# A change to a kernel

A Trainium2 kernel in raw Bass. Each change is traced through the code before it is run; then its result is given, and at the end why.

## The inputs

From the reference program:

~~~python
kernel_name = 'mk_cond_seq_d2_seqx_r2_886ad0'
~~~

The reference program's inputs, by name, type and shape:

~~~text
x: float32 [8, 512, 512]
cond_2048: float32 [8, 1024]
mask_BxS_ik0: int32 [8, 512]
mask_BxSx1_fk1: float32 [8, 512, 1]
L0_cond_norm_scale: float32 [512]
L0_cond_norm_bias: float32 [512]
L0_cond_Wq: float32 [512, 512]
L0_cond_bq: float32 [512]
L0_cond_Wk: float32 [512, 512]
L0_cond_bk: float32 [512]
L0_cond_Wv: float32 [512, 512]
L0_cond_bv: float32 [512]
L0_cond_film_emb_W: float32 [1024, 1024]
L0_cond_film_emb_b: float32 [1024]
L0_cond_film_norm_scale: float32 [512]
L0_cond_film_norm_bias: float32 [512]
L0_cond_film_out_W: float32 [512, 512]
L0_cond_film_out_b: float32 [512]
L1_cond_ln_w: float32 [512]
L1_cond_ln_b: float32 [512]
L1_cond_Wq: float32 [512, 512]
L1_cond_bq: float32 [512]
L1_cond_Wk: float32 [512, 512]
L1_cond_bk: float32 [512]
L1_cond_Wv: float32 [512, 512]
L1_cond_bv: float32 [512]
L1_cond_W_emb: float32 [1024, 1024]
L1_cond_b_emb: float32 [1024]
L1_cond_ln2_w: float32 [512]
L1_cond_ln2_b: float32 [512]
L1_cond_W_out: float32 [512, 512]
L1_cond_b_out: float32 [512]
~~~

## The kernel

This version passes the check below. Parts that the changes do not touch are left out, as marked.

~~~python
from contextlib import ExitStack
import concourse.bass as bass
from concourse import mybir
F32 = mybir.dt.float32
F32R = mybir.dt.float32r
I32 = mybir.dt.int32
ALU = mybir.AluOpType
ACT = mybir.ActivationFunctionType
AX_X = mybir.AxisListType.X
P = 128
BATCHES, SEQ, DIM, EMB = 8, 512, 512, 1024
TILES = SEQ // P
CHUNKS = DIM // P
EMB_CHUNKS = EMB // P
LAYERS = 2
HEADS = (16, 8)
ITERS = LAYERS * BATCHES
EPS = 1e-5
MASKED_0 = -1e30
MASKED_1 = -1e6
Q, K, V, O = range(4)
SPLIT_ORDER = (K, V, Q, O)
FILM_PARTS = 4
FILM_COLS = 2 * DIM // FILM_PARTS
RAW_PARTS = ([("weights", 0, m) for m in (K, V, Q)] + [("film", 0, n) for n in range(FILM_PARTS)]
             + [("weights", 0, O)] + [("film", 1, n) for n in range(FILM_PARTS)]
             + [("weights", 1, m) for m in SPLIT_ORDER])
VCOLS = P + 2
BCOLS = P + 4
GROUP = 256
PARAMS = 5 * CHUNKS + 2 * CHUNKS
LN_SCALE, LN_BIAS, BK, FILM_SCALE, FILM_BIAS, FILM_EMB_BIAS = (r * CHUNKS for r in range(6))
def build_program(nc, a, out):
    with ExitStack() as ctx:
        def sb(name, shape, dt=F32):
            return ctx.enter_context(nc.sbuf_tensor(name, shape, dt))
        def sem(name):
            return ctx.enter_context(nc.semaphore(name))
        x_mid = nc.dram_tensor("x_between_layers", [BATCHES, SEQ, DIM], F32).ap()
        def rows(ap, b):
            return ap[b, :, :].rearrange("(p t) d -> p t d", t=TILES) if isinstance(b, int) else \
                ap[bass.ds(b, 1), :, :].rearrange("a (p t) d -> (a p) t d", t=TILES)
        source = (a["x"], x_mid)
        target = (x_mid, out)
        w_high = [sb(f"w_high_{n}", [P, CHUNKS, DIM], F32R) for n in "qkvo"]
        w_low = [sb(f"w_low_{n}", [P, CHUNKS, DIM], F32R) for n in "qkvo"]
        raw = sb("raw_weights", [P, 2 * CHUNKS, DIM])
        bias_q = sb("bias_q", [P, DIM])
        bias_v = sb("bias_v", [P, CHUNKS, P])
        bias_o = sb("bias_o", [P, DIM])
        param_in = sb("param_in", [LAYERS * PARAMS, P])
        params = sb("params", [P, LAYERS, PARAMS])
        ident = sb("ident", [P, P])
        ones = sb("ones", [P, P], F32R)
        head_blocks = [sb(f"head_blocks_{n}", [P, P]) for n in range(LAYERS)]
        minus_half = sb("minus_half", [P, TILES])
        masked_in = sb("masked_in", [P, BATCHES, TILES], I32)
        k_mask = sb("k_mask", [P, ITERS, TILES])
        v_mask = sb("v_mask", [P, ITERS, TILES])
        sum_mask = sb("sum_mask", [P, ITERS, TILES])
        film_scale = sb("film_scale", [P, ITERS, CHUNKS])
        film_shift = sb("film_shift", [P, ITERS, CHUNKS])
        x_in = sb("x_in", [P, TILES, DIM])
# ... lines 64 to 85 left out
        y_stats = sb("y_stats", [P, TILES, 6])
# ... lines 87 to 91 left out
        gT_low = sb("gT_low", [P, CHUNKS, SEQ], F32R)
        emb = gate[0:BATCHES, :, :].rearrange("p a n -> p (a n)")
        embT = sb("embT", [P, EMB_CHUNKS, BATCHES])
        psum_t = ctx.enter_context(nc.psum_tensor("psum_t", [P, 2, CHUNKS, P], F32))
        psum_w = ctx.enter_context(nc.psum_tensor("psum_w", [P, 2, DIM], F32))
        psum_k = ctx.enter_context(nc.psum_tensor("psum_k", [P, TILES, DIM], F32))
        quads = psum_k[:, :, :].rearrange("p a (b n) -> p (a b) n", n=GROUP)
        att_turned_psum = psum_k[:, 0, :].rearrange("p (g n) -> p g n", n=P)
        att_psum = quads[:, 0:CHUNKS, :]
        film_psum = psum_t[:, 1, 0, 0:2 * CHUNKS * BATCHES].rearrange("p (c b) -> p c b", b=BATCHES)
        def y_psum_of(t):
            at = CHUNKS * (t % 2)
            return quads[:, at:at + CHUNKS, :]
        params_loaded, params_turned, params_ready = sem("params_loaded"), sem("params_turned"), sem("params_ready")
        masks_loaded, consts_step, masks_step = sem("masks_loaded"), sem("consts_step"), sem("masks_step")
        emb_loaded, emb_silu, emb_turned, embT_ready = (
            sem("emb_loaded"), sem("emb_silu"), sem("emb_turned"), sem("embT_ready"))
        film_used, film_step = sem("film_used"), sem("film_step")
        raw_loaded = [sem("raw_loaded_0"), sem("raw_loaded_1")]
        bias_q_loaded, bias_v_loaded, bias_v_ready, bias_o_loaded = (
            sem("bias_q_loaded"), sem("bias_v_loaded"), sem("bias_v_ready"), sem("bias_o_loaded"))
        w_high_ready, w_low_ready = sem("w_high_ready"), sem("w_low_ready")
        x_tile_loaded = [sem(f"x_tile_loaded_{t}") for t in range(TILES)]
        x_loaded, x_stats_done, x_moments_done, x_scale_done, xn_ready = (
            sem("x_loaded"), sem("x_stats_done"), sem("x_moments_done"), sem("x_scale_done"), sem("xn_ready"))
        xT_psum, xT_ready, xT_high_ready, xT_low_ready = (
            sem("xT_psum"), sem("xT_ready"), sem("xT_high_ready"), sem("xT_low_ready"))
        k_psum, k_max_done, k_max_turned, k_top_step, k_shift_ready, k_shift_spread, k_shift_rows_ready, k_shifted, k_exp_ready = (
            sem("k_psum"), sem("k_max_done"), sem("k_max_turned"), sem("k_top_step"),
            sem("k_shift_ready"), sem("k_shift_spread"), sem("k_shift_rows_ready"), sem("k_shifted"), sem("k_exp_ready"))
        v_psum, v_ready, v_masks_ready = sem("v_psum"), sem("v_ready"), sem("v_masks_ready")
        q_psum, q_biased, q_max_done, q_shifted, q_exp_ready = (
            sem("q_psum"), sem("q_biased"), sem("q_max_done"), sem("q_shifted"), sem("q_exp_ready"))
        att_done, att_step, att_built, att_turned, att_ready = (
            sem("att_done"), sem("att_step"), sem("att_built"), sem("att_turned"), sem("att_ready"))
        qT_psum, qT_ready = sem("qT_psum"), sem("qT_ready")
        y_psum, q_rsum_done, y_ready, y_stats_done, y_moments_done, y_scale_done, yn_ready = (
            sem("y_psum"), sem("q_rsum_done"), sem("y_ready"), sem("y_stats_done"),
            sem("y_moments_done"), sem("y_scale_done"), sem("yn_ready"))
        yT_psum, gate_ready, g_high_ready, g_low_ready = (
            sem("yT_psum"), sem("gate_ready"), sem("g_high_ready"), sem("g_low_ready"))
        o_psum, res_loaded, res_biased, o_added, stored = (
            sem("o_psum"), sem("res_loaded"), sem("res_biased"), sem("o_added"), sem("stored"))
        last_stored = sem("last_stored")
        minus_half_ready, head_blocks_ready = sem("minus_half_ready"), sem("head_blocks_ready")
        waits_passed = sem("waits_passed")
        MASK_STEPS = 6
        HEAD_BLOCK_PIECES = sum(2 + 2 * (h // CHUNKS) for h in HEADS)
        ATT_STEPS = 3 + CHUNKS
        FILM_STEPS = 5
        block = ctx.enter_context(nc.Block())
        def wait_apart(eng, semaphore, value):
            eng.wait_ge(semaphore, value)
            eng.sem_inc(waits_passed, 1)
        def run_iterations(eng, iteration, output_stage):
            for layer in range(LAYERS):
                first, last = layer * BATCHES, layer * BATCHES + BATCHES - 1
                iteration(layer, first, first > 0, True)
                with eng.Fori(first + 1, last) as i:
                    iteration(layer, i, True, True)
                iteration(layer, last, True, last + 1 < ITERS)
            output_stage(LAYERS - 1, ITERS - 1)
        def fixed(i, value):
            return isinstance(i, int) and i == value
        LAST_0, FIRST_1 = BATCHES - 1, BATCHES
        @block.sync
        def _(sp):
            def key(layer, name):
                return a[("L0_cond_", "L1_cond_")[layer] + name]
            def load_raw(n):
                kind, layer, part = RAW_PARTS[n]
                if n >= 2:
                    kind_before = RAW_PARTS[n - 2][0]
                    used = sum(p[0] == kind_before for p in RAW_PARTS[:n - 1])
                    if kind_before == "film":
                        sp.wait_ge(film_used, used)
                    else:
                        sp.wait_ge(w_low_ready, CHUNKS * used)
                slot = raw[:, n % 2 * CHUNKS:(n % 2 + 1) * CHUNKS, :]
                if kind == "film":
                    slot = slot.rearrange("p c (h n) -> p (c h) n", n=FILM_COLS)
                    weights = key(layer, ("film_emb_W", "W_emb")[layer])[:, part * FILM_COLS:(part + 1) * FILM_COLS]
                else:
                    weights = key(layer, NAMES[layer][part])
                sp.dma_start(slot, weights.rearrange("(c p) n -> p c n", p=P)).then_inc(raw_loaded[n % 2], 16)
            def load_x(i, layer):
                if layer:
                    sp.wait_ge(stored, 16 * (i - BATCHES + 1))
                sp.dma_start(x_in[:, :, :], rows(source[layer], i - BATCHES * layer)).then_inc(x_loaded, 16)
            def load_bias(layer, m, to, loaded):
                sp.dma_start(to, key(layer, BIAS_NAMES[layer][m]).partition_broadcast(P)).then_inc(loaded, 16)
            bias_v_row = bias_v[:, :, :].rearrange("p g n -> p (g n)")
            for t in range(TILES):
                sp.dma_start(x_in[:, t, :], rows(source[0], 0)[:, t, :]).then_inc(x_tile_loaded[t], 16)
            load_raw(0)
            for layer in range(LAYERS):
                at = layer * PARAMS
                for name in PARAM_NAMES[layer]:
                    n = a[name].shape[0] // P
                    sp.dma_start(param_in[at:at + n, :], a[name].rearrange("(c p) -> c p", p=P))\
                      .then_inc(params_loaded, 16)
                    at += n
            sp.dma_start(emb, a["cond_2048"]).then_inc(emb_loaded, 16)
            sp.dma_start(masked_in[:, :, :], a["mask_BxS_ik0"].rearrange("b (p t) -> p b t", t=TILES))\
              .then_inc(masks_loaded, 16)
            sp.dma_start(v_mask[:, BATCHES:ITERS, :],
                         a["mask_BxSx1_fk1"].rearrange("b (p t) o -> p b (t o)", t=TILES)).then_inc(masks_loaded, 16)
            load_raw(1)
            load_bias(0, Q, bias_q[:, :], bias_q_loaded)
            load_bias(0, V, bias_v_row, bias_v_loaded)
            load_bias(0, O, bias_o[:, :], bias_o_loaded)
            load_raw(2)
            def iteration(layer, i, with_output, with_next):
                if with_next:
                    sp.wait_ge(xT_psum, CHUNKS * (i + 1))
                    load_x(i + 1, 1 if fixed(i, LAST_0) else layer)
                if fixed(i, 0):
                    for n in range(3, 10):
                        load_raw(n)
                if with_output:
                    load_residual(0 if fixed(i, FIRST_1) else layer, i - 1)
                if fixed(i, LAST_0):
                    for n in range(10, 15):
                        load_raw(n)
                    sp.wait_ge(q_biased, TILES * BATCHES)
                    load_bias(1, Q, bias_q[:, :], bias_q_loaded)
                    sp.wait_ge(att_built, BATCHES)
                    load_bias(1, V, bias_v_row, bias_v_loaded)
                if with_output:
                    store(0 if fixed(i, FIRST_1) else layer, i - 1)
                if fixed(i, FIRST_1):
                    load_raw(15)
                    sp.wait_ge(res_biased, TILES * BATCHES)
                    load_bias(1, O, bias_o[:, :], bias_o_loaded)
            def load_residual(layer, j):
                sp.dma_start(x_res[:, :, :], rows(source[layer], j - BATCHES * layer)).then_inc(res_loaded, 16)
            def store(layer, j):
                sp.wait_ge(o_added, TILES * (j + 1))
                sp.dma_start(rows(target[layer], j - BATCHES * layer), x_res[:, :, :]).then_inc(stored, 16)
                wait_apart(sp, stored, 16 * (j + 1))
            def output_stage(layer, j):
                load_residual(layer, j)
                for t in range(TILES):
                    sp.wait_ge(o_added, TILES * j + t + 1)
                    sp.dma_start(rows(target[layer], j - BATCHES * layer)[:, t, :], x_res[:, t, :])\
                      .then_inc(last_stored, 16)
            run_iterations(sp, iteration, output_stage)
            sp.wait_ge(stored, 16 * (ITERS - 1))
            sp.wait_ge(last_stored, 16 * TILES)
        @block.tensor
        def _(pe):
            def split_product(dst, lhs_high, lhs_low, rhs_high, rhs_low, before=None):
                for c in range(CHUNKS):
                    if before is not None:
                        before(c)
                    for n, (lhs, rhs) in enumerate(((lhs_high, rhs_high), (lhs_high, rhs_low), (lhs_low, rhs_high))):
                        last = pe.matmul(dst, lhs(c), rhs[:, c, :], start=(c == 0 and n == 0),
                                         stop=(c == CHUNKS - 1 and n == 2))
                return last
            def project(dst, t, m, before=None):
                return split_product(dst, lambda c: xT_high[:, c, t * P:(t + 1) * P],
                                     lambda c: xT_low[:, c, t * P:(t + 1) * P], w_high[m], w_low[m], before)
            def weights_split(layer, n):
                pe.wait_ge(w_high_ready, CHUNKS * (4 * layer + n + 1))
                pe.wait_ge(w_low_ready, CHUNKS * (4 * layer + n + 1))
            def film_part(layer, part):
# ... lines 258 to 260 left out
                if part == 0:
                    if layer:
                        pe.wait_ge(gate_ready, CHUNKS * LAST_0)
                    else:
                        pe.wait_ge(xT_ready, CHUNKS)
                for m in range(FILM_COLS // P):
                    for c in range(EMB_CHUNKS):
                        mm = pe.matmul(film_psum[:, part * (FILM_COLS // P) + m, :], weights[:, c, m * P:(m + 1) * P],
                                       embT[:, c, :], start=(c == 0), stop=(c == EMB_CHUNKS - 1))
                mm.then_inc(film_used, 1)
            def turn_x(i, c):
                if c == 0:
                    pe.wait_ge(xn_ready, TILES * (i + 1))
                if c >= 2:
                    pe.wait_ge(xT_ready, CHUNKS * i + c - 1)
                elif fixed(i, 0):
                    pe.wait_ge(params_ready, 1)
                else:
                    pe.wait_ge(qT_ready, TILES * (i - 1) + c + 3)
                for t in range(TILES):
                    mm = pe.transpose(psum_t[:, c % 2, t, :], x_in[:, t, c * P:(c + 1) * P], ident[:, :])
                mm.then_inc(xT_psum, 1)
            def turn_y(j, c):
                if c == 0:
                    pe.wait_ge(yn_ready, TILES * (j + 1))
                if c < 2:
                    pe.wait_ge(xT_ready, CHUNKS * (min(j + 2, ITERS) if isinstance(j, int) else j + 2) - 1 + c)
                else:
                    pe.wait_ge(gate_ready, CHUNKS * j + c - 1)
                for t in range(TILES):
                    mm = pe.transpose(psum_t[:, c % 2, t, :], y[:, t, c * P:(c + 1) * P], ident[:, :])
                mm.then_inc(yT_psum, 1)
            def out_projection(layer, j, t, alone=False):
                def gate_split(c):
                    pe.wait_ge(g_low_ready, CHUNKS * j + c + 1)
                if t == 0:
                    weights_split(layer, 3)
                if t >= 2 or alone:
                    pe.wait_ge(o_added, TILES * j + t - 1)
                else:
                    pe.wait_ge(q_biased, TILES * (j + 1) + t + 3)
                split_product(psum_w[:, t % 2, :], lambda c: gT_high[:, c, t * P:(t + 1) * P],
                              lambda c: gT_low[:, c, t * P:(t + 1) * P], w_high[O], w_low[O],
                              gate_split if t == 0 else None).then_inc(o_psum, 1)
            def output_stage(layer, j):
                for c in range(CHUNKS):
                    turn_y(j, c)
                for t in range(TILES):
                    out_projection(layer, j, t, alone=True)
            pe.wait_ge(params_loaded, 16 * 6 * LAYERS)
            pe.wait_ge(consts_step, 3)
            pe.transpose(psum_t[:, 0, 0, 0:LAYERS * PARAMS], param_in[:, :],
                         ident[0:LAYERS * PARAMS, 0:LAYERS * PARAMS]).then_inc(params_turned, 1)
            for c in range(CHUNKS):
                turn_x(0, c)
                if c == 1:
                    pe.wait_ge(emb_silu, 1)
                    for n in range(EMB_CHUNKS):
                        mm = pe.transpose(psum_w[:, 0, n * BATCHES:(n + 1) * BATCHES],
                                          emb[:, n * P:(n + 1) * P], ident[0:BATCHES, 0:BATCHES])
                    mm.then_inc(emb_turned, 1)
            def iteration(layer, i, with_output, with_next):
                def k_ready(c):
                    if fixed(i, 0):
                        pe.wait_ge(w_low_ready, c + 1)
                    pe.wait_ge(xT_low_ready, CHUNKS * i + c + 1)
                if fixed(i, FIRST_1):
                    weights_split(1, 0)
                for t in range(TILES):
                    if not fixed(i, 0):
                        if t == 0:
                            pe.wait_ge(y_ready, TILES * (i - 1) + 3)
                        if t == 2:
                            pe.wait_ge(y_ready, TILES * i)
                    if with_output and t == 3:
                        turn_y(i - 1, 0)
                        turn_y(i - 1, 1)
                    project(psum_k[:, t, :], t, K, k_ready if t == 0 else None).then_inc(k_psum, 1)
                def v_projection(t):
                    if t >= 2:
                        pe.wait_ge(v_ready, TILES * i + t - 1)
                    project(psum_w[:, t % 2, :], t, V).then_inc(v_psum, 1)
                if fixed(i, layer * BATCHES):
                    weights_split(layer, 1)
                if fixed(i, 0):
                    pe.wait_ge(embT_ready, 1)
                if with_output:
                    turn_y(i - 1, 2)
                    turn_y(i - 1, 3)
                v_projection(0)
                v_projection(1)
                pe.wait_ge(k_max_done, TILES * (i + 1))
                if with_output:
                    pe.wait_ge(gate_ready, CHUNKS * (i - 1) + 3)
                else:
                    pe.wait_ge(xT_ready, CHUNKS * i + 3)
                for c in range(CHUNKS):
                    mm = pe.transpose(psum_t[:, 0, c, :], k_max[:, c * P:(c + 1) * P], ident[:, :])
                mm.then_inc(k_max_turned, 1)
                if fixed(i, LAST_0):
                    film_part(1, 0)
# ... lines 362 to 375 left out
                for t in range(TILES):
                    if t < 2:
                        pe.wait_ge(v_ready, TILES * i + t + 3)
                    else:
                        pe.wait_ge(q_biased, TILES * i + t - 1)
                    project(psum_w[:, t % 2, :], t, Q).then_inc(q_psum, 1)
                    if fixed(i, 0) and t % 2:
                        film_part(0, 1 + t // 2)
# ... lines 384 to 386 left out
                for g in range(CHUNKS):
                    for t in range(TILES):
                        mm = pe.matmul(att_psum[:, g, 0:VCOLS], k_exp[:, t, g * P:(g + 1) * P], v[:, t, g, :],
                                       start=(t == 0), stop=(t == TILES - 1))
                mm.then_inc(att_done, 1)
                if fixed(i, 0):
                    film_part(0, 3)
                def turn_att():
                    pe.wait_ge(att_built, i + 1)
                    for g in range(CHUNKS):
                        mm = pe.transpose(att_turned_psum[:, g, :], att_of[layer][:, g, 0:P], ident[:, :])
                    mm.then_inc(att_turned, 1)
                def turn_q(t):
                    pe.wait_ge(q_exp_ready, TILES * i + t + 1)
                    if t == 0:
                        pe.wait_ge(k_shift_rows_ready, i + 1)
                    elif t == 1:
                        if fixed(i, 0) or fixed(i, LAST_0):
                            pe.wait_ge(film_step, FILM_STEPS * (2 if i else 1))
                        elif with_output:
                            pe.wait_ge(gate_ready, CHUNKS * i)
# ... lines 408 to 411 left out
                    for c in range(CHUNKS):
                        mm = pe.transpose(psum_t[:, t % 2, c, :], q[:, t, c * P:(c + 1) * P], ident[:, :])
                    mm.then_inc(qT_psum, 1)
                def attend(t):
                    pe.wait_ge(qT_ready, TILES * i + t + 1)
                    if t == 0:
                        pe.wait_ge(att_ready, i + 1)
                    if t >= 2:
                        pe.wait_ge(y_ready, TILES * i + t - 1)
                    for g in range(CHUNKS):
                        mm = pe.matmul(y_psum_of(t)[:, g, 0:BCOLS], qT[:, t, g, :], att_of[layer][:, g, :],
                                       start=True, stop=True)
                    mm.then_inc(y_psum, 1)
                out_layer = 0 if fixed(i, FIRST_1) else layer
                if with_output:
# ... lines 427 to 454 left out
        def _(dve):
            def next_x(i):
                if not fixed(i, 0):
                    dve.wait_ge(x_loaded, 16 * i)
                for t in range(TILES):
                    if fixed(i, 0):
                        dve.wait_ge(x_tile_loaded[t], 16)
                    dve.bn_stats(x_stats[:, t, :], x_in[:, t, :]).then_inc(x_stats_done, 1)
                for t in range(TILES):
                    wait_apart(dve, x_stats_done, TILES * i + t + 1)
                    dve.bn_aggr(x_moments[:, t, :], x_stats[:, t, :]).then_inc(x_moments_done, 1)
            def next_xn(i):
                dve.wait_ge(x_scale_done, 2 * (i + 1))
                dve.wait_ge(x_moments_done, TILES * (i + 1))
                for t in range(TILES):
                    dve.tensor_scalar(x_in[:, t, :], x_in[:, t, :], x_moments[:, t, 0:1], x_rstd[:, t:t + 1],
                                      ALU.subtract, ALU.mult).then_inc(xn_ready, 1)
            def split_weights(layer, n):
                m = SPLIT_ORDER[n]
                slot = RAW_PARTS.index(("weights", layer, m)) % 2
                for c in range(CHUNKS):
                    dve.wait_ge(w_high_ready, CHUNKS * (4 * layer + n) + c + 1)
                    dve.tensor_tensor(w_low[m][:, c, :], raw[:, slot * CHUNKS + c, :], w_high[m][:, c, :],
                                      ALU.subtract).then_inc(w_low_ready, 1)
            def v_bias_blocks(layer):
                dve.wait_ge(bias_v_loaded, 16 * (layer + 1))
                dve.wait_ge(head_blocks_ready, HEAD_BLOCK_PIECES)
                dve.tensor_tensor(bias_v[:, :, :], bias_v[:, :, :],
                                  head_blocks[layer][:, :].unsqueeze(1).to_broadcast([P, CHUNKS, P]), ALU.mult)\
                   .then_inc(bias_v_ready, 1)
            dve.memset(minus_half[:, :], -0.5).then_inc(minus_half_ready, 1)
            next_x(0)
            dve.wait_ge(params_turned, 1)
            dve.tensor_copy(params[:, :, :].rearrange("p l r -> p (l r)"),
                            psum_t[:, 0, 0, 0:LAYERS * PARAMS]).then_inc(params_ready, 1)
            next_xn(0)
            split_weights(0, 0)
            dve.wait_ge(emb_turned, 1)
            dve.tensor_copy(embT[:, :, :].rearrange("p c b -> p (c b)"),
                            psum_w[:, 0, 0:EMB_CHUNKS * BATCHES]).then_inc(embT_ready, 1)
            dve.wait_ge(masks_loaded, 32)
            m0, m1 = slice(0, BATCHES), slice(BATCHES, ITERS)
            dve.memset(sum_mask[:, m1, :], 1.0).then_inc(masks_step, 1)
            dve.tensor_scalar(k_mask[:, m0, :], masked_in[:, :, :], 1.0, MASKED_0,
                              ALU.is_equal, ALU.mult).then_inc(masks_step, 1)
            dve.tensor_scalar(v_mask[:, m0, :], masked_in[:, :, :], 1.0, None, ALU.not_equal).then_inc(masks_step, 1)
# ... lines 501 to 510 left out
                def param(r):
                    return params[:, layer, r:r + CHUNKS].unsqueeze(2).to_broadcast([P, CHUNKS, BATCHES])
# ... lines 513 to 524 left out
            def normalise_y(j):
                dve.wait_ge(y_scale_done, 2 * (j + 1))
                dve.wait_ge(y_moments_done, TILES * (j + 1))
                for t in range(TILES):
                    dve.tensor_scalar(y[:, t, :], y[:, t, :], y_moments[:, t, 0:1], y_rstd[:, t:t + 1],
                                      ALU.subtract, ALU.mult).then_inc(yn_ready, 1)
            def split_gate(j, c):
                dve.wait_ge(g_high_ready, CHUNKS * j + c + 1)
                dve.tensor_tensor(gT_low[:, c, :], gate[:, c % 2, :], gT_high[:, c, :], ALU.subtract)\
                   .then_inc(g_low_ready, 1)
            def add_residual(j, t):
                dve.wait_ge(o_psum, TILES * j + t + 1)
                dve.wait_ge(res_biased, TILES * j + t + 1)
                dve.tensor_tensor(x_res[:, t, :], x_res[:, t, :], psum_w[:, t % 2, :], ALU.add).then_inc(o_added, 1)
            def output_stage(layer, j):
                normalise_y(j)
                for c in range(CHUNKS):
                    split_gate(j, c)
                for t in range(TILES):
                    add_residual(j, t)
            def iteration(layer, i, with_output, with_next):
# ... lines 546 to 551 left out
                for t in range(TILES):
                    dve.wait_ge(k_psum, TILES * i + t + 1)
                    mask = k_mask[:, bass.ds(i, 1), t:t + 1].rearrange("p a t -> p (a t)")
                    if t == 0:
                        dve.tensor_scalar(k_max[:, :], psum_k[:, t, :], mask, None, ALU.add).then_inc(k_max_done, 1)
                    else:
                        dve.wait_ge(k_max_done, TILES * i + t)
                        dve.scalar_tensor_tensor(out=k_max[:, :], in0=psum_k[:, t, :], scalar=mask,
                                                 in1=k_max[:, :], op0=ALU.add, op1=ALU.max).then_inc(k_max_done, 1)
                if with_output:
                    for c in range(CHUNKS):
                        split_gate(i - 1, c)
                dve.wait_ge(k_max_turned, i + 1)
                dve.tensor_reduce(k_top[:, 0, :], psum_t[:, 0, :, :], AX_X, ALU.max).then_inc(k_top_step, 1)
                dve.wait_ge(k_top_step, 3 * i + 1)
                dve.tensor_tensor(k_top[:, 1, :], k_top[:, 0, :], params[:, layer, BK:BK + CHUNKS], ALU.add).then_inc(k_top_step, 1)
                dve.wait_ge(k_top_step, 3 * i + 2)
                dve.tensor_tensor(k_top[:, 2, :], params[:, layer, BK:BK + CHUNKS], k_top[:, 1, :], ALU.subtract).then_inc(k_top_step, 1)
                dve.wait_ge(k_top_step, 3 * i + 3)
                dve.tensor_tensor(k_shift[:, :, :], ident[:, :].unsqueeze(1).to_broadcast([P, CHUNKS, P]),
                                  k_top[:, 2, :].unsqueeze(2).to_broadcast([P, CHUNKS, P]), ALU.mult)\
                   .then_inc(k_shift_ready, 1)
# ... lines 574 to 607 left out
                for g in range(CHUNKS):
                    mm = dve.scalar_tensor_tensor(out=att[:, g, 0:P], in0=bias_v[:, g, :],
                                                  scalar=att_scale[:, 1, g:g + 1], in1=att[:, g, 0:P],
                                                  op0=ALU.mult, op1=ALU.add)
                mm.then_inc(att_ready if layer else att_built, 1)
                if fixed(i, 0) or fixed(i, LAST_0):
                    film(1 if i else 0)
# ... lines 615 to 625 left out
                for t in range(TILES):
                    if t == 2 and with_output and with_next:
                        add_residual(i - 1, 3)
                        if fixed(i, LAST_0):
# ... lines 630 to 633 left out
                    dve.reciprocal(rsum, ps[:, :, P:P + per_group]).then_inc(q_rsum_done, 1)
                    dve.wait_ge(q_rsum_done, TILES * i + t + 1)
                    dve.tensor_tensor(
                        y[:, t, :].rearrange("p (g h e) -> p g h e", g=CHUNKS, h=per_group),
                        ps[:, :, 0:P].rearrange("p g (h e) -> p g h e", h=per_group),
                        rsum.unsqueeze(3).to_broadcast([P, CHUNKS, per_group, width]), ALU.mult).then_inc(y_ready, 1)
                for t in range(TILES):
                    dve.wait_ge(y_ready, TILES * i + t + 1)
                    dve.bn_stats(y_stats[:, t, :], y[:, t, :]).then_inc(y_stats_done, 1)
                for t in range(TILES):
                    wait_apart(dve, y_stats_done, TILES * i + t + 1)
                    dve.bn_aggr(y_moments[:, t, :], y_stats[:, t, :]).then_inc(y_moments_done, 1)
                if not with_next:
                    for t in range(1, TILES):
                        add_residual(i - 1, t)
                if fixed(i, 0):
                    split_weights(0, 3)
                if fixed(i, LAST_0):
                    split_weights(1, 2)
                if fixed(i, FIRST_1):
                    split_weights(1, 3)
            run_iterations(dve, iteration, output_stage)
        @block.scalar
        def _(act):
            def split_weights(layer, n):
                m = SPLIT_ORDER[n]
                at = RAW_PARTS.index(("weights", layer, m))
                act.wait_ge(raw_loaded[at % 2], 16 * (at // 2 + 1))
                if layer:
                    act.wait_ge({K: k_psum, V: v_psum, Q: q_psum, O: o_psum}[m], TILES * BATCHES)
                for c in range(CHUNKS):
                    act.copy(w_high[m][:, c, :], raw[:, at % 2 * CHUNKS + c, :]).then_inc(w_high_ready, 1)
            def scale_x(i, layer):
                for c in range(CHUNKS):
                    act.wait_ge(xT_psum, CHUNKS * i + c + 1)
                    if c >= 2:
                        act.wait_ge(xT_low_ready, CHUNKS * i + c - 1)
                    act.activation(xT[:, c % 2, :], psum_t[:, c % 2, :, :].rearrange("p t s -> p (t s)"),
                                   ACT.Identity, scale=params[:, layer, LN_SCALE + c:LN_SCALE + c + 1],
                                   bias=params[:, layer, LN_BIAS + c:LN_BIAS + c + 1]).then_inc(xT_ready, 1)
                    act.wait_ge(xT_ready, CHUNKS * i + c + 1)
                    act.copy(xT_high[:, c, :], xT[:, c % 2, :]).then_inc(xT_high_ready, 1)
            split_weights(0, 0)
            act.wait_ge(emb_loaded, 16)
            act.activation(emb, emb, ACT.Silu).then_inc(emb_silu, 1)
            act.wait_ge(params_ready, 1)
            scale_x(0, 0)
            split_weights(0, 1)
            split_weights(0, 2)
            def activate(j, c):
                act.wait_ge(yT_psum, CHUNKS * j + c + 1)
                if c >= 2:
                    act.wait_ge(g_low_ready, CHUNKS * j + c - 1)
                cond = bass.ds(j, 1)
                act.activation(gate[:, c % 2, :], psum_t[:, c % 2, :, :].rearrange("p t s -> p (t s)"), ACT.Silu,
                               scale=film_scale[:, cond, c:c + 1].rearrange("p a c -> p (a c)"),
                               bias=film_shift[:, cond, c:c + 1].rearrange("p a c -> p (a c)")).then_inc(gate_ready, 1)
                act.wait_ge(gate_ready, CHUNKS * j + c + 1)
                act.copy(gT_high[:, c, :], gate[:, c % 2, :]).then_inc(g_high_ready, 1)
            def output_stage(layer, j):
                for c in range(CHUNKS):
                    activate(j, c)
            def iteration(layer, i, with_output, with_next):
                if with_output:
                    for c in range(CHUNKS):
                        activate(i - 1, c)
                def mask_v(t):
                    act.wait_ge(v_psum, TILES * i + t + 1)
                    act.activation(v[:, t, :, 0:P], psum_w[:, t % 2, :].rearrange("p (g n) -> p g n", g=CHUNKS),
                                   ACT.Copy, scale=v_mask[:, bass.ds(i, 1), t:t + 1].rearrange("p a t -> p (a t)"))\
                       .then_inc(v_ready, 1)
                if fixed(i, 0):
                    act.wait_ge(masks_step, MASK_STEPS)
                mask_v(0)
                mask_v(1)
                mask_v(2)
                act.wait_ge(k_shift_spread, i + 1)
                act.copy(k_shift_rows[:, :], psum_t[:, 0, :, :].rearrange("p c n -> p (c n)"))\
                   .then_inc(k_shift_rows_ready, 1)
                for t in range(TILES):
                    act.wait_ge(k_shifted, TILES * i + t + 1)
                    act.activation(k_exp[:, t, :], k_exp[:, t, :], ACT.Exp,
                                   bias=k_mask[:, bass.ds(i, 1), t:t + 1].rearrange("p a t -> p (a t)"))\
                       .then_inc(k_exp_ready, 1)
                mask_v(3)
                for t in range(TILES):
                    act.wait_ge(q_shifted, TILES * i + t + 1)
                    act.activation(q[:, t, :], q[:, t, :], ACT.Exp).then_inc(q_exp_ready, 1)
                if fixed(i, LAST_0):
                    split_weights(1, 0)
                    split_weights(1, 1)
                for t in range(TILES):
                    act.wait_ge(qT_psum, TILES * i + t + 1)
                    act.copy(qT[:, t, :, :], psum_t[:, t % 2, :, :]).then_inc(qT_ready, 1)
                if with_next:
                    scale_x(i + 1, 1 if fixed(i, LAST_0) else layer)
                if fixed(i, 0):
                    split_weights(0, 3)
                if fixed(i, LAST_0):
                    split_weights(1, 2)
                if fixed(i, FIRST_1):
                    split_weights(1, 3)
            run_iterations(act, iteration, output_stage)
        @block.gpsimd
        def _(pool):
            def scale_of(moments, var, rstd, count, done, i):
                wait_apart(pool, count, TILES * (i + 1))
                pool.tensor_scalar(var[:, :], moments[:, :, 1], EPS, None, ALU.add).then_inc(done, 1)
                pool.wait_ge(done, 2 * i + 1)
                pool.tensor_tensor(rstd[:, :], var[:, :], minus_half[:, :], ALU.pow).then_inc(done, 1)
            def split_x(i):
                for c in range(CHUNKS):
                    pool.wait_ge(xT_high_ready, CHUNKS * i + c + 1)
                    pool.tensor_tensor(xT_low[:, c, :], xT[:, c % 2, :], xT_high[:, c, :], ALU.subtract)\
                        .then_inc(xT_low_ready, 1)
            pool.memset(ident[:, :], 0.0).then_inc(consts_step, 1)
            pool.memset(ones[:, :].bitcast(F32), 1.0).then_inc(consts_step, 1)
            pool.wait_ge(consts_step, 2)
# ... lines 752 to 769 left out
            def bias_residual(j):
                pool.wait_ge(res_loaded, 16 * (j + 1))
                for t in range(TILES):
                    pool.tensor_tensor(x_res[:, t, :], x_res[:, t, :], bias_o[:, :], ALU.add)\
                        .then_inc(res_biased, 1)
            def output_stage(layer, j):
                bias_residual(j)
            def iteration(layer, i, with_output, with_next):
                width = DIM // HEADS[layer]
                if not (isinstance(i, int) and i == 0):
                    pool.wait_ge(att_done, i)
                for n, table in enumerate((sum_mask, v_mask)):
                    row = table[:, bass.ds(i, 1), :].rearrange("p a t -> p (a t)")
                    pool.tensor_copy(v[:, :, :, P + n], row.unsqueeze(2).to_broadcast([P, TILES, CHUNKS]))\
                        .then_inc(v_masks_ready, 1)
                if with_next:
                    scale_of(x_moments, x_var, x_rstd, x_moments_done, x_scale_done, i + 1)
                if with_output:
                    bias_residual(i - 1)
                for t in range(TILES):
                    pool.wait_ge(q_max_done, TILES * i + t + 1)
                    rows_q = q[:, t, :].rearrange("p (h e) -> p h e", e=width)
                    pool.tensor_tensor(rows_q, rows_q, q_max[:, t, 0:HEADS[layer]].unsqueeze(2)
                                       .to_broadcast([P, HEADS[layer], width]), ALU.subtract).then_inc(q_shifted, 1)
                if with_next:
                    split_x(i + 1)
                scale_of(y_moments, y_var, y_rstd, y_moments_done, y_scale_done, i)
                if fixed(i, FIRST_1):
                    pool.wait_ge(bias_o_loaded, 32)
            run_iterations(pool, iteration, output_stage)
NAMES = ({Q: "Wq", K: "Wk", V: "Wv", O: "film_out_W"}, {Q: "Wq", K: "Wk", V: "Wv", O: "W_out"})
BIAS_NAMES = ({Q: "bq", K: "bk", V: "bv", O: "film_out_b"}, {Q: "bq", K: "bk", V: "bv", O: "b_out"})
PARAM_NAMES = (
# ... lines 803 to 806 left out
def kernel(**inputs):
# ... lines 808 to 812 left out
    for name, value in inputs.items():
        value = np.ascontiguousarray(value)
        arrays[f"in_{name}"] = value
        aps[name] = nc.dram_tensor(f"in_{name}", value.shape, mybir.dt.from_np(value.dtype),
                                   kind="ExternalInput").ap()
    out = nc.dram_tensor("out_x", (BATCHES, SEQ, DIM), F32, kind="ExternalOutput").ap()
# ... lines 819 to 822 left out
~~~

## The check

Each version is built for the chip and then run in the instruction-level simulator with its race detector on. The run must end, and the outputs must be finite and agree with the reference within bounds. A version can fail by a data race, a semaphore race, a deadlock, NaN or inf, wrong values, a read of memory that it has not written, or a refusal by the build. The simulator fills memory that was never written with NaN and refuses most reads of bytes that still belong to an earlier tile. The race detector takes semaphore waits and drains, with what follows from them, as order. Queue order serves between TensorE's matmuls and transposes, except in the row-tile case below; on another engine it does not order a compute instruction's write after an earlier compute instruction's read, whatever the distance. It also counts as data races, when nothing orders them, two engines on one PSUM bank and 32-partition quadrant, reads included; two matmuls from different row tiles of one tiling mode into one bank and quadrant; and two Pool instructions in which different Q7 cores both read or both write the same 16 partitions, the cores being counted from each operand's start partition. A wait on an engine's compute instruction covers its earlier compute instructions. Most reads of SBUF or PSUM bytes last written under another tensor's name are refused, padding included.

## Change 1, to the kernel above

~~~diff
--- before.py
+++ after.py
@@ -48,12 +48,13 @@
         bias_q = sb("bias_q", [P, DIM])
         bias_v = sb("bias_v", [P, CHUNKS, P])
         bias_o = sb("bias_o", [P, DIM])
-        param_in = sb("param_in", [LAYERS * PARAMS, P])
+        param_in = sb("param_in", [PARAMS, LAYERS, P])
         params = sb("params", [P, LAYERS, PARAMS])
         ident = sb("ident", [P, P])
         ones = sb("ones", [P, P], F32R)
         head_blocks = [sb(f"head_blocks_{n}", [P, P]) for n in range(LAYERS)]
         minus_half = sb("minus_half", [P, TILES])
+        table_scratch = sb("table_scratch", [P, 2])
         masked_in = sb("masked_in", [P, BATCHES, TILES], I32)
         k_mask = sb("k_mask", [P, ITERS, TILES])
         v_mask = sb("v_mask", [P, ITERS, TILES])
@@ -102,7 +103,8 @@
         def y_psum_of(t):
             at = CHUNKS * (t % 2)
             return quads[:, at:at + CHUNKS, :]
-        params_loaded, params_turned, params_ready = sem("params_loaded"), sem("params_turned"), sem("params_ready")
+        params_loaded = [sem("params_loaded_0"), sem("params_loaded_1")]
+        params_turned, params_ready = sem("params_turned"), sem("params_ready")
         masks_loaded, consts_step, masks_step = sem("masks_loaded"), sem("consts_step"), sem("masks_step")
         emb_loaded, emb_silu, emb_turned, embT_ready = (
             sem("emb_loaded"), sem("emb_silu"), sem("emb_turned"), sem("embT_ready"))
@@ -133,6 +135,7 @@
         o_psum, res_loaded, res_biased, o_added, stored = (
             sem("o_psum"), sem("res_loaded"), sem("res_biased"), sem("o_added"), sem("stored"))
         last_stored = sem("last_stored")
+        table_loaded = sem("table_loaded")
         minus_half_ready, head_blocks_ready = sem("minus_half_ready"), sem("head_blocks_ready")
         waits_passed = sem("waits_passed")
         MASK_STEPS = 6
@@ -180,18 +183,20 @@
                 sp.dma_start(x_in[:, :, :], rows(source[layer], i - BATCHES * layer)).then_inc(x_loaded, 16)
             def load_bias(layer, m, to, loaded):
                 sp.dma_start(to, key(layer, BIAS_NAMES[layer][m]).partition_broadcast(P)).then_inc(loaded, 16)
+            def load_params(layer):
+                at = 0
+                for name in PARAM_NAMES[layer]:
+                    n = a[name].shape[0] // P
+                    sp.dma_start(param_in[at:at + n, layer, :], a[name].rearrange("(c p) -> c p", p=P))\
+                      .then_inc(params_loaded[layer], 16)
+                    at += n
             bias_v_row = bias_v[:, :, :].rearrange("p g n -> p (g n)")
             for t in range(TILES):
                 sp.dma_start(x_in[:, t, :], rows(source[0], 0)[:, t, :]).then_inc(x_tile_loaded[t], 16)
             load_raw(0)
-            for layer in range(LAYERS):
-                at = layer * PARAMS
-                for name in PARAM_NAMES[layer]:
-                    n = a[name].shape[0] // P
-                    sp.dma_start(param_in[at:at + n, :], a[name].rearrange("(c p) -> c p", p=P))\
-                      .then_inc(params_loaded, 16)
-                    at += n
+            load_params(0)
             sp.dma_start(emb, a["cond_2048"]).then_inc(emb_loaded, 16)
+            load_params(1)
             sp.dma_start(masked_in[:, :, :], a["mask_BxS_ik0"].rearrange("b (p t) -> p b t", t=TILES))\
               .then_inc(masks_loaded, 16)
             sp.dma_start(v_mask[:, BATCHES:ITERS, :],
@@ -202,6 +207,8 @@
             load_bias(0, O, bias_o[:, :], bias_o_loaded)
             load_raw(2)
             def iteration(layer, i, with_output, with_next):
+                if fixed(i, FIRST_1):
+                    load_raw(15)
                 if with_next:
                     sp.wait_ge(xT_psum, CHUNKS * (i + 1))
                     load_x(i + 1, 1 if fixed(i, LAST_0) else layer)
@@ -220,7 +227,6 @@
                 if with_output:
                     store(0 if fixed(i, FIRST_1) else layer, i - 1)
                 if fixed(i, FIRST_1):
-                    load_raw(15)
                     sp.wait_ge(res_biased, TILES * BATCHES)
                     load_bias(1, O, bias_o[:, :], bias_o_loaded)
             def load_residual(layer, j):
@@ -273,9 +279,7 @@
                     pe.wait_ge(xn_ready, TILES * (i + 1))
                 if c >= 2:
                     pe.wait_ge(xT_ready, CHUNKS * i + c - 1)
-                elif fixed(i, 0):
-                    pe.wait_ge(params_ready, 1)
-                else:
+                elif not fixed(i, 0):
                     pe.wait_ge(qT_ready, TILES * (i - 1) + c + 3)
                 for t in range(TILES):
                     mm = pe.transpose(psum_t[:, c % 2, t, :], x_in[:, t, c * P:(c + 1) * P], ident[:, :])
@@ -307,18 +311,22 @@
                     turn_y(j, c)
                 for t in range(TILES):
                     out_projection(layer, j, t, alone=True)
-            pe.wait_ge(params_loaded, 16 * 6 * LAYERS)
+            def turn_params(layer):
+                pe.wait_ge(params_loaded[layer], 16 * len(PARAM_NAMES[layer]))
+                pe.transpose(psum_w[:, layer, 0:PARAMS], param_in[:, layer, :], ident[0:PARAMS, 0:PARAMS])\
+                  .then_inc(params_turned, 1)
+            def turn_condition():
+                pe.wait_ge(emb_silu, 1)
+                for c in range(EMB_CHUNKS):
+                    mm = pe.transpose(psum_w[:, 1, P + c * BATCHES:P + (c + 1) * BATCHES],
+                                      emb[:, c * P:(c + 1) * P], ident[0:BATCHES, 0:BATCHES])
+                mm.then_inc(emb_turned, 1)
             pe.wait_ge(consts_step, 3)
-            pe.transpose(psum_t[:, 0, 0, 0:LAYERS * PARAMS], param_in[:, :],
-                         ident[0:LAYERS * PARAMS, 0:LAYERS * PARAMS]).then_inc(params_turned, 1)
-            for c in range(CHUNKS):
-                turn_x(0, c)
-                if c == 1:
-                    pe.wait_ge(emb_silu, 1)
-                    for n in range(EMB_CHUNKS):
-                        mm = pe.transpose(psum_w[:, 0, n * BATCHES:(n + 1) * BATCHES],
-                                          emb[:, n * P:(n + 1) * P], ident[0:BATCHES, 0:BATCHES])
-                    mm.then_inc(emb_turned, 1)
+            turn_x(0, 0)
+            turn_x(0, 1)
+            turn_params(0)
+            turn_x(0, 2)
+            turn_x(0, 3)
             def iteration(layer, i, with_output, with_next):
                 def k_ready(c):
                     if fixed(i, 0):
@@ -339,11 +347,15 @@
                 def v_projection(t):
                     if t >= 2:
                         pe.wait_ge(v_ready, TILES * i + t - 1)
+                    elif t == 1 and fixed(i, 0):
+                        pe.wait_ge(embT_ready, 1)
                     project(psum_w[:, t % 2, :], t, V).then_inc(v_psum, 1)
                 if fixed(i, layer * BATCHES):
                     weights_split(layer, 1)
                 if fixed(i, 0):
-                    pe.wait_ge(embT_ready, 1)
+                    turn_params(1)
+                    turn_condition()
+                    pe.wait_ge(params_ready, 1)
                 if with_output:
                     turn_y(i - 1, 2)
                     turn_y(i - 1, 3)
@@ -482,16 +494,15 @@
                 dve.tensor_tensor(bias_v[:, :, :], bias_v[:, :, :],
                                   head_blocks[layer][:, :].unsqueeze(1).to_broadcast([P, CHUNKS, P]), ALU.mult)\
                    .then_inc(bias_v_ready, 1)
+            dve.memset(table_scratch[:, :], 0.0).then_inc(table_loaded, 1)
             dve.memset(minus_half[:, :], -0.5).then_inc(minus_half_ready, 1)
             next_x(0)
-            dve.wait_ge(params_turned, 1)
-            dve.tensor_copy(params[:, :, :].rearrange("p l r -> p (l r)"),
-                            psum_t[:, 0, 0, 0:LAYERS * PARAMS]).then_inc(params_ready, 1)
+            def copy_params(layer):
+                dve.wait_ge(params_turned, layer + 1)
+                dve.tensor_copy(params[:, layer, :], psum_w[:, layer, 0:PARAMS]).then_inc(params_ready, 1)
             next_xn(0)
+            copy_params(0)
             split_weights(0, 0)
-            dve.wait_ge(emb_turned, 1)
-            dve.tensor_copy(embT[:, :, :].rearrange("p c b -> p (c b)"),
-                            psum_w[:, 0, 0:EMB_CHUNKS * BATCHES]).then_inc(embT_ready, 1)
             dve.wait_ge(masks_loaded, 32)
             m0, m1 = slice(0, BATCHES), slice(BATCHES, ITERS)
             dve.memset(sum_mask[:, m1, :], 1.0).then_inc(masks_step, 1)
@@ -558,6 +569,11 @@
                         dve.wait_ge(k_max_done, TILES * i + t)
                         dve.scalar_tensor_tensor(out=k_max[:, :], in0=psum_k[:, t, :], scalar=mask,
                                                  in1=k_max[:, :], op0=ALU.add, op1=ALU.max).then_inc(k_max_done, 1)
+                if fixed(i, 0):
+                    copy_params(1)
+                    dve.wait_ge(emb_turned, 1)
+                    dve.tensor_copy(embT[:, :, :].rearrange("p c b -> p (c b)"),
+                                    psum_w[:, 1, P:P + EMB_CHUNKS * BATCHES]).then_inc(embT_ready, 1)
                 if with_output:
                     for c in range(CHUNKS):
                         split_gate(i - 1, c)
@@ -637,9 +653,9 @@
                         y[:, t, :].rearrange("p (g h e) -> p g h e", g=CHUNKS, h=per_group),
                         ps[:, :, 0:P].rearrange("p g (h e) -> p g h e", h=per_group),
                         rsum.unsqueeze(3).to_broadcast([P, CHUNKS, per_group, width]), ALU.mult).then_inc(y_ready, 1)
-                for t in range(TILES):
-                    dve.wait_ge(y_ready, TILES * i + t + 1)
-                    dve.bn_stats(y_stats[:, t, :], y[:, t, :]).then_inc(y_stats_done, 1)
+                    for s in range(t - 1, t + 1) if t % 2 else ():
+                        dve.wait_ge(y_ready, TILES * i + s + 1)
+                        dve.bn_stats(y_stats[:, s, :], y[:, s, :]).then_inc(y_stats_done, 1)
                 for t in range(TILES):
                     wait_apart(dve, y_stats_done, TILES * i + t + 1)
                     dve.bn_aggr(y_moments[:, t, :], y_stats[:, t, :]).then_inc(y_moments_done, 1)
@@ -673,11 +689,15 @@
                                    bias=params[:, layer, LN_BIAS + c:LN_BIAS + c + 1]).then_inc(xT_ready, 1)
                     act.wait_ge(xT_ready, CHUNKS * i + c + 1)
                     act.copy(xT_high[:, c, :], xT[:, c % 2, :]).then_inc(xT_high_ready, 1)
+            def preload_silu():
+                act.activation(table_scratch[:, 1:2], table_scratch[:, 0:1], ACT.Silu).then_inc(table_loaded, 1)
+            act.wait_ge(table_loaded, 1)
+            preload_silu()
             split_weights(0, 0)
+            act.wait_ge(params_ready, 1)
+            scale_x(0, 0)
             act.wait_ge(emb_loaded, 16)
             act.activation(emb, emb, ACT.Silu).then_inc(emb_silu, 1)
-            act.wait_ge(params_ready, 1)
-            scale_x(0, 0)
             split_weights(0, 1)
             split_weights(0, 2)
             def activate(j, c):
@@ -704,18 +724,17 @@
                        .then_inc(v_ready, 1)
                 if fixed(i, 0):
                     act.wait_ge(masks_step, MASK_STEPS)
-                mask_v(0)
-                mask_v(1)
-                mask_v(2)
+                for t in range(TILES - 1):
+                    mask_v(t)
                 act.wait_ge(k_shift_spread, i + 1)
                 act.copy(k_shift_rows[:, :], psum_t[:, 0, :, :].rearrange("p c n -> p (c n)"))\
                    .then_inc(k_shift_rows_ready, 1)
+                mask_v(TILES - 1)
                 for t in range(TILES):
                     act.wait_ge(k_shifted, TILES * i + t + 1)
                     act.activation(k_exp[:, t, :], k_exp[:, t, :], ACT.Exp,
                                    bias=k_mask[:, bass.ds(i, 1), t:t + 1].rearrange("p a t -> p (a t)"))\
                        .then_inc(k_exp_ready, 1)
-                mask_v(3)
                 for t in range(TILES):
                     act.wait_ge(q_shifted, TILES * i + t + 1)
                     act.activation(q[:, t, :], q[:, t, :], ACT.Exp).then_inc(q_exp_ready, 1)
@@ -727,6 +746,8 @@
                     act.copy(qT[:, t, :, :], psum_t[:, t % 2, :, :]).then_inc(qT_ready, 1)
                 if with_next:
                     scale_x(i + 1, 1 if fixed(i, LAST_0) else layer)
+                act.wait_ge(table_loaded, i + 2)
+                preload_silu()
                 if fixed(i, 0):
                     split_weights(0, 3)
                 if fixed(i, LAST_0):
~~~

### Trace

1. Hunks in order.
- `param_in` becomes `[PARAMS, LAYERS, P]` = [28, 2, 128]; `table_scratch` [128, 2] is new.
- `params_loaded` becomes two semaphores; `table_loaded` is new.
- sync: `load_params(0)`, then emb, then `load_params(1)`; `load_raw(15)` moves to the head of iteration 8.
- PE: `turn_x(0, 0..1)` loses its `params_ready` wait. Parameters now turn into `psum_w[:, layer, 0:28]`, the condition into `psum_w[:, 1, 128:192]`. `turn_params(1)`, `turn_condition()` and a `params_ready` wait enter iteration 0; `v_projection(1)` waits `embT_ready`.
- DVE: memset of scratch; `copy_params(0)` after `next_xn(0)`; `copy_params(1)` and the embT copy after the k_max loop of iteration 0; `bn_stats` of y is paired inside the y loop.
- ACT: `preload_silu`, emb Silu after `scale_x(0, 0)`, `mask_v(3)` before the k exps, a preload at each iteration's end.

2. Parameter shapes. The chunk counts total 28 per layer; the old wait of `16 * 6 * LAYERS` gives six names each, matching `16 * len(...)`. A layer's transpose reads [28, 128] with a 28×28 identity and writes [128, 28] fp32 inside one 2 KiB bank. Both operands start at partition 0, and TensorE may write PSUM. Each semaphore's wait is for its full total, 96, so partial DMA counts cannot meet it early.

3. Does the start-up deadlock? PE waits `consts_step` 3, then `turn_x(0,0)` waits `xn_ready` 4. DVE reaches `next_xn(0)` without needing parameters. PE then turns chunk 1 and `turn_params(0)`, DVE copies, `params_ready` becomes 1, and ACT's `scale_x(0, 0)` starts. `turn_x(0,2)` needs `xT_ready` 1, which follows. No cycle here.

4. Is psum_t safe without the removed wait? The wait protected the parameter columns of `psum_t[:, 0, 0, ...]`. Those are no longer used, so `turn_x(0,0)` and `turn_x(0,1)` are the first writers of their banks.

5. psum_w bank 0. `turn_params(0)` writes it and DVE's `copy_params(0)` reads it. The next PE writer is `v_projection(0)` in iteration 0, after `pe.wait_ge(params_ready, 1)`. That value can come only from copy 0, since `copy_params(1)` is later on DVE and itself increments second. Bank 0 is ordered.

6. psum_w bank 1. PE's stream in iteration 0, after the four K projections, is: `turn_params(1)` writes columns 0:28 and increments `params_turned` to 2; `pe.wait_ge(emb_silu, 1)`; eight transposes write columns 128, 136, ..., 184 up to 192 of the same bank; `emb_turned` becomes 1. DVE's stream after four k_max steps is: `dve.wait_ge(params_turned, 2)`; the `tensor_copy` reads `psum_w[:, 1, 0:28]`; only then `dve.wait_ge(emb_turned, 1)`. Is the parameter read ordered against the condition transposes?

7. The read before the transposes would need PE to wait on something that follows the copy. PE waits `emb_silu` 1, which ACT gives after `scale_x(0, 0)` and `emb_loaded`. That chain carries `params_ready` 1, xT and its split, none of which follows `copy_params(1)`. The `params_ready` wait with value 1 comes after the transposes and is met by copy 0. So this direction has no edge.

8. The transposes before the read would need DVE to wait on `emb_turned`, a later PE increment or something that follows from them before the copy. It waits `k_psum` 4 and `params_turned` 2, both from earlier PE instructions. A wait on an engine's compute instruction covers its earlier compute instructions, not what comes after. The omitted DVE lines at the iteration's head could supply such an edge by waiting on `emb_turned` or on a PE increment that follows it, such as a `v_psum`. But PE's `v_projection(1)` needs `embT_ready`, given later on DVE. A wait for `v_psum` 1 there would be odd, and the k_max loop needs nothing of it. The printed lines leave the pair unordered.

9. The columns are disjoint, but that does not help. In the Trainium skill's PSUM page, a TensorE write and a VectorE read on one bank and 32-partition quadrant collide even at disjoint columns, and guarding goes by bank and quadrant. All 128 partitions are touched by both. The check counts this as a data race. In the likely schedule DVE is finishing the fourth k_max while PE, with emb already activated, transposes; the overlap need not occur for the ordering to be absent.

10. The embT copy itself waits `emb_turned` 1, and `v_projection(1)` waits `embT_ready` 1 before rewriting bank 1. That part closes.

11. `table_loaded`: the DVE memset gives 1, ACT waits 1 and its first preload gives 2. Iteration 0 waits 2 and gives 3; iteration 8 waits 10; iteration 15 waits 17. Each is met by ACT's own earlier increment. Column 0 is written before it is read.

12. `load_raw(15)`: part 13 is weights, and six weight parts lie in the first 14, so it waits `w_low_ready` 24. Slot 1 is free once layer 1's V is split. ACT splits it in iteration 7; DVE's matching lines are left out. The split of part 13 does not visibly need anything sync issues later.

13. `mask_v(3)` before the exps waits `v_psum` 4i+4. V projection 3 needs `v_ready` 4i+2, given by `mask_v(1)`. Its exact place on PE is left out, so a cycle cannot be read from print. Q projection 0 needs `v_ready` 4i+3, from `mask_v(2)`, and projection 1 needs the fourth.

14. Paired `bn_stats`: t=1 handles s=0,1 and t=3 handles 2,3, each waiting its own `y_ready`; `y_stats_done` still gains four. Layer 1 parameters are first read by ACT at the end of iteration 7, long after the iteration 0 copy through the semaphore chain.

15. Weighing: the start-up, scratch and bn changes close. The bank 1 pair in iteration 0, PE's condition transposes against DVE's `copy_params(1)`, has no edge in either direction and is met early in the run. The forecast is a data race reported as a PSUM bank conflict; a hang through the omitted placement of V projection 3 is a lesser possibility.

Verdict before the run: it fails with a data race (chance of passing: 6 in 100).

### Result

The version failed with a data race.

~~~text
PsumBankConflict: PSUM bank conflict (core 0): DVE READ(psum_w) and the earlier PE WRITE(psum_w) both use PSUM bank 3, partitions 0-31, and nothing orders them: the earlier instruction is PE instruction #74 and engine DVE is only synchronized with PE instructions through #66.
Prior Instruction I-307 :  PE Matmult out=[dt.float32@psum_w_set+696:[[1024, 128], [1, 8]]] in=[dt.float32@ident_set:[[128, 8], [1, 8]], dt.float32@gate_set+896:[[1024, 8], [1, 128]]] start_tensor_calc=True stop_tensor_calc=True is_transpose=True tile_size=(32, 128) tile_position=(0, 0)  update:S[emb_turned]++1
Current Instruction I-2535 : DVE TensorCopy wait:S[params_turned]>=2 out=[dt.float32@params_set+28:[[56, 128], [1, 28]]] in=[dt.float32@psum_w_set+512:[[1024, 128], [1, 28]]]  update:S[params_ready]++1
~~~

## Trying a fix

Steps 6 to 9 found this. PE instruction #74 is the eighth transpose of `turn_condition`, incrementing `emb_turned`; #66, `turn_params(1)`, is what `params_turned` 2 covers. Bank 3 is `psum_w[:, 1]`. Taking the existing `emb_turned` wait before `copy_params(1)` supplies the missing edge.

~~~diff
--- before.py
+++ after.py
@@ -571,6 +571,6 @@
                                                  in1=k_max[:, :], op0=ALU.add, op1=ALU.max).then_inc(k_max_done, 1)
                 if fixed(i, 0):
+                    dve.wait_ge(emb_turned, 1)
                     copy_params(1)
-                    dve.wait_ge(emb_turned, 1)
                     dve.tensor_copy(embT[:, :, :].rearrange("p c b -> p (c b)"),
                                     psum_w[:, 1, P:P + EMB_CHUNKS * BATCHES]).then_inc(embT_ready, 1)
~~~

`emb_turned` 1 covers all eight transposes, and `v_projection(1)` rewrites the bank only after `embT_ready`, which follows both DVE reads. No cycle arises: `emb_silu` and the transposes need nothing from `copy_params(1)`, and PE's `params_ready` 1 comes from the first copy. No count changes. The remaining risk is a later fault hidden behind this one, chiefly left-out waits around `mask_v(TILES - 1)`, now placed before the k exps, or around the earlier `load_raw(15)`. Chance of passing: 83 in 100.

The patched version passed the check.

The run confirms that the reordered wait closes the pair, that no fault was hidden behind it, and that the left-out lines bring no deadlock; the patched version was not run on a chip. The patch cures the fault. It gives up only the overlap of the layer 1 copy with the condition's transposes. A PE wait for `params_ready` 2 before `turn_condition()` would be another place, untested.

## Why change 1 failed

The rule that decides is in the check and in the Trainium skill's PSUM page: two engines are kept apart by bank and 32-partition quadrant, not by address. Before the change the parameters were turned into `psum_t` and the condition into `psum_w[:, 0, ...]`, different banks, and `turn_x` waited for `params_ready` before reusing the first. The skill says overlapping accesses raise `PSUM_COLLISION` and mostly give the reader wrong data, so on a chip the run would end with that error, and `params` of layer 1 could be wrong, whenever the two overlap.

The trace in hindsight. The forecast was right and for the real cause. Step 6 set out both streams, steps 7 and 8 looked for an edge in each direction, and step 9 applied the bank rule.

Step 14 is false in "first read by ACT at the end of iteration 7". DVE's `film(1 if i else 0)` runs earlier in that iteration, and its `param(r)` view is likely of layer 1, though the lines around it are left out. PE waits for `film_step` 10 before `turn_q(1)`, ahead of ACT's `scale_x`. The conclusion stands, since that read also follows the iteration 0 copy through the semaphore chain: PE waits for `embT_ready` before `v_projection(1)`, and DVE later waits for `q_psum`.

Step 6 leaves `weights_split(0, 1)` out of PE's stream, where it stands between the K projections and `turn_params(1)`. Its waits cannot follow `copy_params(1)`, which itself waits for `turn_params(1)`, so step 7 still holds.

Step 8 leaned on omitted DVE lines, and the message settles them: nothing there ordered DVE after the condition's transposes. Step 2's six names per layer and steps 12 and 13 also touched unprinted lines. The patched version keeps the moved `load_raw(15)` and `mask_v` call, so neither hangs in the simulator.

To carry over. When two PE results with separate semaphores are packed into one PSUM bank, check that each read by the other engine is ordered against every PE write to the same bank and quadrant, either after the write or before it, even when the columns are disjoint.
